# A change to a kernel

A Trainium2 kernel in Tile for eight cores. Each change is traced through the code before it is run; then its result is given, and at the end why.

## The inputs

From the reference program:

~~~python
kernel_name = 'mk_cond_seq_d1_seqx_r2_d9c5c8'
~~~

The reference program's inputs, by name, type and shape, before any split over the cores:

~~~text
x: bfloat16 [2, 2048, 512]
cond_1024: bfloat16 [2, 512]
L0_cond_Wc: bfloat16 [512, 3072]
L0_cond_bc: bfloat16 [3072]
L0_cond_Wq: bfloat16 [512, 512]
L0_cond_bq: bfloat16 [512]
L0_cond_Wk: bfloat16 [512, 512]
L0_cond_bk: bfloat16 [512]
L0_cond_Wv: bfloat16 [512, 512]
L0_cond_bv: bfloat16 [512]
L0_cond_Wo: bfloat16 [512, 512]
L0_cond_bo: bfloat16 [512]
L0_cond_W1: bfloat16 [512, 2048]
L0_cond_b1: bfloat16 [2048]
L0_cond_W2: bfloat16 [2048, 512]
L0_cond_b2: bfloat16 [512]
~~~

## The kernel

This version passes the check below.

~~~python
import contextlib
from concourse import bass, mybir
from concourse.libnrt import (
    TRN2_NUM_CORES_PER_NODE,
    PhysicalAddress,
    get_dma_mask_from_physical,
    logical_to_physical_core_id,
)
from concourse.kernels.custom_comms.operand import DstId, remote_transfer
BF = mybir.dt.bfloat16
F32 = mybir.dt.float32
ALU = mybir.AluOpType
AF = mybir.ActivationFunctionType
ET = mybir.EngineType
NODE = TRN2_NUM_CORES_PER_NODE
GROUPS = [list(range(8))]
S = 2048
H = 512
EPS = 1e-5
LMIN = 1e-26
LMAX = 1e30
BQ = [512, 512, 512, 256, 256]
SL = [0, 1, 2, 3, 3]
RO = [0, 0, 0, 0, 64]
BR = [n // 4 for n in BQ]
NQB = 5
NCH = 4
PLAIN = (0, 1, 2, 3, 4, 5, 8, 12, 13)
PSUM = bass.MemoryType.PSUM
def input_shard_spec():
    return {}
def _phys(arm, rank):
    node_id_4 = arm.node_id_4
    lg = arm.logical % NODE
    return logical_to_physical_core_id(lg - lg % 8 + rank, node_id_4 & 1, trn_type="TRN2")
def _pick(ps, pd, taken, n):
    free = get_dma_mask_from_physical(ps, pd) & ~taken
    mine = [e for e in range(16) if free >> e & 1][:n]
    assert len(mine) == n, (ps, pd, hex(free))
    return sum(1 << e for e in mine)
def kernel(tc, ins, outs):
    nc = tc.nc
    out = outs[0]
    ins = {k: v[(slice(None),) * len(v.shape)] for k, v in ins.items()}
    x = ins["x"].rearrange("b s f -> (b s) f")
    Wc, bc = ins["L0_cond_Wc"], ins["L0_cond_bc"]
    cond = ins["cond_1024"]
    Wq, Wk, Wv, Wo = (ins["L0_cond_W" + n] for n in "qkvo")
    bq, bk, bv, bo = (ins["L0_cond_b" + n] for n in "qkvo")
    W1, b1, W2, b2 = (ins["L0_cond_" + n] for n in ("W1", "b1", "W2", "b2"))
    pid = nc.sync.partition_id()
    bat = nc.sync.snap(pid // 4)
    grp = nc.sync.snap(pid % 4)
    es = contextlib.ExitStack()
    with es:
        es_r = es.enter_context(contextlib.ExitStack())
        es_m = contextlib.ExitStack()
        es_m.enter_context(tc.manual_schedule(engines={ET.PE, ET.Activation, ET.SP, ET.DVE, ET.Pool}))
        cst = es.enter_context(tc.tile_pool(name="cst", bufs=1))
        sm = es.enter_context(tc.tile_pool(name="sm", bufs=6))
        pp = es.enter_context(tc.tile_pool(name="pp", bufs=6))
        yp = es.enter_context(tc.tile_pool(name="yp", bufs=2))
        ps_s = es.enter_context(tc.tile_pool(name="ps_s", bufs=3, space=PSUM))
        ps_a = es.enter_context(tc.tile_pool(name="ps_a", bufs=1, space=PSUM))
        ps_m = es.enter_context(tc.tile_pool(name="ps_m", bufs=1, space=PSUM))
        early = contextlib.ExitStack()
        def T(shape, dt, name):
            return cst.tile(shape, dt, name=name)
        def mm(o, l, r, a, z, **kw):
            nc.tensor.matmul(o, l, r, start=a, stop=z, **kw)
        def bank(shape, dt):
            return ps_m.tile(shape, dt, name="ps")
        kT = [T([128, 512], BF, f"kT{c}") for c in range(NCH)]
        kS = [T([128, 512], BF, f"kS{c}") for c in range(NCH)]
        qT = [T([128, 512], BF, f"qT{c}") for c in range(NCH)]
        qS = [T([128, 512], BF, f"qS{c}") for c in range(NCH)]
        va = [T([128, 4, 4, 33], BF, f"va{c}") for c in range(NCH)]
        xnT = [T([128, 4, 512], BF, f"xnT{c}") for c in range(NCH)]
        wcgf = T([128, 16 * H], BF, "wcg")
        wcg = wcgf[:].rearrange("p (k n) -> p k n", k=4)
        wo = T([128, 4, H], BF, "wo")
        w1 = T([128, 4, 2048], BF, "w1")
        w2 = T([128, 16, H], BF, "w2")
        b1T = T([128, 16], BF, "b1T")
        bcT = T([128, 24], BF, "bcT")
        bcast = T([128, 4, H], BF, "bcast")
        xo = T([128, 4, H], BF, "xo")
        gath = [T([128, 8, H], BF, f"gath{q}") for q in range(3)]
        gath.append([wcgf[:, 2048 * i:2048 + 2048 * i].rearrange("p (a b) -> p a b", a=8) for i in range(2)])
        yall = T([128, 4, 4, 128], BF, "yall")
        bqkv = T([128, 3], BF, "bqkv")
        RL = T([128, 2 * NQB, 4, 2, 1], F32, "RL")
        flg = T([1, 8, 16], F32, "flg")
        nc.gpsimd.memset(RL[:], 1.0)
        onec = T([128, 1], F32, "onec")
        nc.gpsimd.memset(onec[:], 1.0)
        wmk = T([128, 4, 128], BF, "wmk")
        wmq = T([128, 4, 128], BF, "wmq")
        wmv = T([128, 4, 128], BF, "wmv")
        cT = T([128, 4], BF, "cT")
        xs = early.enter_context(tc.tile_pool(name="xs", bufs=16))
        ea = early.enter_context(tc.tile_pool(name="ea", bufs=1))
        xw = early.enter_context(tc.tile_pool(name="xw", bufs=4))
        wca = ea.tile([128, 4, 1024], BF, name="wca")
        wqkv = [ea.tile([128, 4, 128], BF, name=f"w{n}") for n in "qkv"]
        Wcv = Wc.rearrange("(k p) n -> p k n", p=128)
        bcv = bc.rearrange("(j p) -> p j", p=128)
        nc.scalar.dma_start(out=wca[:, :, 0:512], in_=Wcv[:, :, 0:512])
        tiny = T([128, 1], F32, "tiny")
        nc.vector.memset(tiny[:], 0.0)
        nc.scalar.activation(tiny[:], tiny[:], AF.Exp)
        xt = {}
        def load_x(t):
            xt[t] = xs.tile([128, H], BF, name="xx")
            nc.sync.dma_start(out=xt[t][:], in_=x[bass.ds(bat * S + t * 128, 128), :])
        def load_w(i, W):
            nc.sync.dma_start(out=wqkv[i][:], in_=W.rearrange("(k p) n -> p k n", p=128)[:, :, bass.ds(grp * 128, 128)])
        load_x(0)
        nc.sync.dma_start(out=cT[:], in_=cond[bass.ds(bat, 1), :].rearrange("o (k p) -> p (o k)", p=128))
        for t in range(1, 4):
            load_x(t)
        nc.sync.dma_start(out=wca[:, :, 512:1024], in_=Wcv[:, :, 512:1024])
        nc.sync.dma_start(out=bcT[:, 0:8], in_=bcv[:, 0:8])
        load_w(1, Wk)
        load_w(0, Wq)
        for i, bb in ((1, bk), (0, bq), (2, bv)):
            nc.sync.dma_start(out=bqkv[:, i:i + 1], in_=bb[bass.ds(grp * 128, 128)].unsqueeze(1))
        load_x(4)
        load_x(5)
        load_w(2, Wv)
        for t in range(6, 16):
            load_x(t)
        ident = T([128, 128], BF, "ident")
        nc.gpsimd.memset(ident[:], 0.0)
        nc.gpsimd.affine_select(out=ident[:], in_=ident[:], compare_op=ALU.not_equal, fill=1.0,
                                base=0, pattern=[[-1, 128]], channel_multiplier=1)
        mhalf = T([128, 4], F32, "mhalf")
        nc.gpsimd.memset(mhalf[:], -0.5)
        for c in range(NCH):
            nc.gpsimd.memset(va[c][:, :, :, 32:33], 1.0)
        warm = T([128, 512], BF, "warm")
        wps = [ps_a.tile([128, 512], F32, name="acc")]
        def warmup(n):
            ps = wps[0]
            for _ in range(n):
                mm(ps[:], warm[:, 0:128], warm[:], True, True)
        c6T = T([128, 24], F32, "c6T")
        def cond_cols(j0, j1, w, wo_):
            ps = bank([128, 512], F32)
            for j in range(j0, j1):
                for k in range(4):
                    mm(ps[:, j - j0:j - j0 + 1], w[:, k, j * 128 - wo_:(j + 1) * 128 - wo_], sT[:, k:k + 1], k == 0, k == 3)
            nc.vector.tensor_add(c6T[:, j0:j1], ps[:, 0:j1 - j0], bcT[:, j0:j1])
        def stats(src, mv, ro=slice(0, 128)):
            st = sm.tile([128, 6], F32, name="st")
            nc.vector.bn_stats(st[ro], src)
            nc.vector.bn_aggr(mv, st[ro])
        def rstd(mv, rs, n, ro=slice(0, 128)):
            ve = sm.tile([128, 4], F32, name="ve")
            nc.vector.tensor_scalar_add(ve[ro, 0:n], mv, EPS)
            nc.gpsimd.tensor_tensor(rs, ve[ro, 0:n], mhalf[ro, 0:n], op=ALU.pow)
        xnt = {}
        lnp = {}
        def ln_stats(p):
            mv = sm.tile([128, 4, 2], F32, name="mv")
            rs = sm.tile([128, 4], F32, name="rs")
            for i in range(2):
                stats(xt[2 * p + i][:], mv[:, i])
            rstd(mv[:, 0:2, 1], rs[:, 0:2], 2)
            lnp[p] = mv, rs
        def ln_norm(p, e1):
            mv, rs = lnp[p]
            for i, eng in ((0, nc.vector), (1, e1)):
                xnt[2 * p + i] = xw.tile([128, H], BF, name="xn")
                eng.tensor_scalar(xnt[2 * p + i][:], xt[2 * p + i][:], mv[:, i, 0:1], rs[:, i:i + 1],
                                  op0=ALU.subtract, op1=ALU.mult)
        def transposes(pt, t0):
            for i in range(2):
                for k in range(4):
                    nc.tensor.transpose(pt[:, k, i * 128:(i + 1) * 128], xnt[t0 + i][:, k * 128:(k + 1) * 128], ident[:])
        nc.vector.memset(warm[:], 0.0)
        warmup(16)
        mv0 = sm.tile([128, 4, 2], F32, name="mv")
        rs0 = sm.tile([128, 4], F32, name="rs")
        lnp[0] = mv0, rs0
        stats(xt[0][:], mv0[:, 0])
        stats(xt[1][:], mv0[:, 1])
        rstd(mv0[:, 0:2, 1], rs0[:, 0:2], 2)
        ec = T([128, 4], F32, "ec")
        rc = T([128, 4], F32, "rc")
        sT = T([128, 4], BF, "sT")
        def silu_c():
            nc.scalar.activation(ec[:], cT[:], AF.Exp, scale=-1.0)
            nc.vector.tensor_scalar_add(ec[:], ec[:], 1.0)
            nc.vector.reciprocal(rc[:], ec[:])
            nc.vector.tensor_mul(sT[:], rc[:], cT[:])
        silu_c()
        stats(xt[2][:], mv0[:, 2])
        ln_norm(0, nc.vector)
        stats(xt[3][:], mv0[:, 3])
        rstd(mv0[:, 2:4, 1], rs0[:, 2:4], 2)
        lnp[1] = mv0[:, 2:4], rs0[:, 2:4]
        pt0 = ps_s.tile([128, 2, 4, 256], BF, name="sp")
        transposes(pt0[:, 0], 0)
        nc.scalar.activation(xnT[0][:, :, 0:256], pt0[:, 0], AF.Copy)
        warmup(4)
        cond_cols(0, 8, wca, 0)
        sc1 = T([128, 4], F32, "sc1")
        nc.vector.tensor_scalar_add(sc1[:], c6T[:, 4:8], 1.0)
        shb = T([128, 4], BF, "shb")
        nc.vector.tensor_copy(shb[:], c6T[:, 0:4])
        ln_norm(1, nc.vector)
        warmup(2)
        transposes(pt0[:, 1], 2)
        psb = bank([128, 512], F32)
        for i in (1, 0, 2):
            for k in range(4):
                mm(psb[:, i:i + 1], wqkv[i][:, k], shb[:, k:k + 1], k == 0, k == 3)
        cqkv = T([128, 3], F32, "cqkv")
        for k in range(4):
            nc.scalar.activation(wmq[:, k, 0:128], wqkv[0][:, k], AF.Copy, scale=sc1[:, k:k + 1])
        for k in range(4):
            nc.vector.tensor_scalar_mul(wmk[:, k, 0:128], wqkv[1][:, k], sc1[:, k:k + 1])
        nc.vector.tensor_copy(xnT[0][:, :, 256:512], pt0[:, 1])
        nc.vector.tensor_add(cqkv[:], psb[:, 0:3], bqkv[:])
        for k in range(4):
            nc.gpsimd.tensor_scalar_mul(wmv[:, k], wqkv[2][:, k], sc1[:, k:k + 1])
        def proj(ps, w, o, c):
            for k in range(4):
                mm(ps, w[:, k, o:o + 128], xnT[c][:, k], k == 0, k == 3)
        warmup(4)
        pkk = ps_s.tile([128, 2, 512], F32, name="sp")
        pkq = ps_s.tile([128, 2, 512], F32, name="sp")
        proj(pkk[:, 0], wmk, 0, 0)
        proj(pkq[:, 0], wmq, 0, 0)
        ln_stats(2)
        nc.vector.tensor_scalar_add(kT[0][:], pkk[:, 0], cqkv[:, 1:2])
        nc.scalar.activation(qT[0][:], pkq[:, 0], AF.Identity, bias=cqkv[:, 0:1])
        ln_norm(2, nc.vector)
        ln_stats(3)
        half = {}
        def v_proj(c, hf):
            if hf == 0:
                half["v"] = bank([128, 4, 128], F32)
            ps = half["v"]
            for t in range(2 * hf, 2 * hf + 2):
                for k in range(4):
                    mm(ps[:, t], xnT[c][:, k, t * 128:(t + 1) * 128], wmv[:, k], k == 0, k == 3)
            if hf:
                nc.vector.tensor_copy(va[c][:, :, :, 0:32], ps[:].rearrange("p t (h d) -> p t h d", h=4))
        def chunk_T(c, h):
            if c == 1 and h == 1:
                pt = ps_a.tile([128, 4, 256], BF, name="acc")
            else:
                pt = bank([128, 4, 256], BF)
            transposes(pt, c * 4 + 2 * h)
            nc.vector.tensor_copy(xnT[c][:, :, h * 256:(h + 1) * 256], pt[:])
        def dup(dst, src):
            nc.sync.dma_start(out=dst[64:128, :], in_=src[0:64, :])
            nc.sync.dma_start(out=dst[0:64, :], in_=src[64:128, :])
        def chunk_P(w, dst, dS, i, c, hf):
            if hf == 0:
                half["p"] = bank([128, 512], F32)
            ps = half["p"]
            for k in range(2 * hf, 2 * hf + 2):
                mm(ps[:], w[:, k], xnT[c][:, k], k == 0, k == 3)
            if hf:
                nc.vector.tensor_scalar_add(dst[c][:], ps[:], cqkv[:, i:i + 1])
                dup(dS[c], dst[c])
        def chunk_K(c, hf):
            chunk_P(wmk, kT, kS, 1, c, hf)
            if hf:
                load_gates(c)
        def chunk_Q(c, hf):
            chunk_P(wmq, qT, qS, 0, c, hf)
        segs = [(0, [0]), (0, [1]), (1, [0]), (0, [2]), (1, [1]), (0, [3]), (1, [2, 3])]
        segs += [(q, [0, 1, 2, 3]) for q in range(2, NQB)]
        seq = []
        for q, cs in segs:
            step = 1024 // BQ[q]
            kts = range(cs[0] * 4, cs[-1] * 4 + 4, step)
            for pr in range(2):
                seq += [(q, pr, kt, kt == kts[0], kt == kts[-1], (cs[0] > 0, cs[-1] == 3)) for kt in kts]
        NIT = len(seq)
        slots = {}
        ptl = {}
        accs = {}
        accS = [[T([128, 4, 2, 33], F32, f"accS{q}{p}") for p in range(2)] for q in range(2)]
        ys = {}
        def qk_mm(tiles, q, pr, kt, plain):
            n = BQ[q]
            nk = 512 // n
            def qcols(t, r):
                if n == 512:
                    return t[r:r + 32, :]
                return t[r:r + 32, :].rearrange("p (s u c) -> p u s c", u=2, c=64)[:, q - 3]
            for kk in range(nk):
                for odd in range(2):
                    k1 = kt + odd * nk + kk
                    own = (pr == 0) != bool(odd) or plain
                    base = pr * 64 if plain else odd * 64
                    k_, q_ = (kT, qT) if own else (kS, qS)
                    for h in range(2):
                        r = base + h * 32
                        mm(tiles[odd][:, h, kk * n:(kk + 1) * n], k_[k1 // 4][r:r + 32, (k1 % 4) * 128:(k1 % 4 + 1) * 128],
                           qcols(q_[SL[q]], r), True, True, tile_position=(r, 0))
        def emit_qk(j):
            q, pr, kt = seq[j][:3]
            tiles = [ps_s.tile([128, 2, 512], F32, name="sp") for _ in range(2)]
            qk_mm(tiles, q, pr, kt, j in PLAIN)
            slots[j] = tiles
        def emit_exp(j, i):
            p = pp.tile([128, 2, 512], BF, name="p")
            nc.scalar.activation(p[:], slots[j][i][:], AF.Exp, scale=1.0 / 32.0)
            ptl[j, i] = p
        def emit_pv(j):
            q, pr, kt0, first, last, (cont, fin) = seq[j]
            ns = BQ[q] // 128
            nk = 4 // ns
            if first:
                accs[0] = ps_a.tile([128, 512], F32, name="acc")
            acc = accs[0][:, 0:264].rearrange("p (s h d) -> p s h d", s=4, h=2)
            for i in range(2):
                p = ptl.pop((j, i))
                for kk in range(nk):
                    kt = kt0 + i * nk + kk
                    for h in range(2):
                        for s in range(ns):
                            mm(acc[:, s, h], p[:, h, (kk * ns + s) * 128:(kk * ns + s + 1) * 128], va[kt // 4][:, kt % 4, pr * 2 + h],
                               first and i == 0 and kk == 0 and h == 0 and s == 0, last and i == 1 and kk == nk - 1,
                               skip_group_check=True)
            if not last:
                return
            src = acc
            if not fin or cont:
                src = accS[q][pr]
                if cont:
                    nc.vector.tensor_add(src[:], acc, src[:])
                else:
                    nc.vector.tensor_copy(src[:], acc)
                if not fin:
                    return
            if q not in ys:
                ys[q] = yp.tile([128, 4, 4, 32], BF, name="y")
            y = ys[q]
            rl = RL[:, 2 * q + pr, 0:ns]
            nc.vector.reciprocal(rl, src[:, 0:ns, :, 32:33])
            nc.vector.tensor_mul(y[:, 0:ns, pr * 2:pr * 2 + 2], src[:, 0:ns, :, 0:32], rl.broadcast_to([128, ns, 2, 32]))
        st = {}
        def y_T(q):
            ns = BQ[q] // 128
            if q == NQB - 1:
                pt = ps_s.tile([128, 2, 8, 128], BF, name="sp")[:, 0, 0:4]
            else:
                pt = bank([128, 4, 128], BF)
            for s in range(ns):
                nc.tensor.transpose(pt[:, s], ys[q][:, s].rearrange("p h d -> p (h d)"), ident[:])
            yT = yp.tile([128, 512], BF, name="yT")
            nc.vector.tensor_scalar_add(yT[:, 0:BQ[q]].rearrange("p (s f) -> p s f", f=128), pt[:, 0:ns], cqkv[:, 2:3])
            exchange(q, yT)
        def exchange(q, yT):
            tcc = st["cc"]
            arr = tcc.sems[q]
            R = BR[q]
            for arm in tc.SwitchCoreId([ET.Pool], n=4 * NODE):
                rank = arm.logical % 8
                me = arm.pa.phys
                taken = 0
                trs = []
                for s in range(4):
                    pd = _phys(arm, rank // 4 * 4 + s)
                    m = _pick(me, pd, taken, 4)
                    taken |= m
                    pa = PhysicalAddress.from_phys(pd)
                    trs.append(remote_transfer(dst_ids=[DstId(rid=arm.pa.rid, pnc=pa.pnc)], dma_engine_mask=m,
                                               remote_sem=arr.sem, src=yT[:, s * R:(s + 1) * R], dst=yall[:, SL[q], rank % 4, RO[q]:RO[q] + R]))
                tcc.remote_dma_fused(trs)
            tcc.wait_inc(arr, 16, acquire=[yall[:, SL[q], :, RO[q]:RO[q] + R]])
        def gather(q, ot, h0, n, sem):
            tcc = st["cc"]
            g = gath[q][h0 // 256] if n == 256 else gath[q]
            arr = tcc.sems[sem]
            inc = tcc.remote_dma_broadcast_einops(g[:], ot, remote_sem=arr, repeat="R p f -> S p R f")
            tcc.wait_inc(arr, inc, acquire=[g[:]])
            for b in range(2):
                nc.sync.dma_start(out=out[b, q * 512:q * 512 + 512, h0:h0 + n].rearrange("(s p) f -> p s f", p=128),
                                  in_=g[:, b * 4:b * 4 + 4])
        def mlp(q):
            d = st.setdefault("d34", {}) if q >= 3 else {}
            wk = st["wk"]
            R = BR[q]
            sl = SL[q]
            ro = slice(RO[q], RO[q] + R)
            al = slice(0, RO[q] + R)
            def wo_mm(i, ps=None):
                if i == 0:
                    d["wops"] = bank([128, 512], F32) if ps is None else ps
                ps = d["wops"]
                st["open"] = i == 0
                if q == 4 and i == 0:
                    mm(ps[al], ident[:], xo[:, sl], True, False)
                for g in range(2 * i, 2 * i + 2):
                    mm(ps[al], yall[:, sl, g, al], wo[:, g], g == 0 and q < 4, g == 3)
                if i == 0:
                    return
                if q < 3:
                    d["x1"] = wk.tile([128, H], F32, name="x1")
                elif q == 3:
                    d["x1"] = T([128, H], F32, "x1l")
                if q < 4:
                    x1 = d["x1"]
                    nc.vector.tensor_add(x1[ro], ps[ro], xo[ro, sl])
                else:
                    x1 = ps
                mv = sm.tile([128, 4, 2], F32, name="mv")
                rs = sm.tile([128, 4], F32, name="rs")
                stats(x1[ro], mv[ro, 0], ro)
                rstd(mv[ro, 0:1, 1], rs[ro, 0:1], 1, ro)
                d["mv"] = mv, rs
            def norm2():
                x1, (mv, rs) = d["x1"] if q < 4 else d["wops"], d["mv"]
                if q < 4:
                    d["xn"] = wk.tile([128, H], BF, name="xn2")
                xn = d["xn"]
                nc.vector.tensor_scalar(xn[ro], x1[ro], mv[ro, 0, 0:1], rs[ro, 0:1], op0=ALU.subtract, op1=ALU.mult)
            def add_b2():
                x1 = d["x1"]
                nc.vector.tensor_add(x1[ro], (x1 if q < 4 else d["wops"])[ro], gbias[ro, 1])
            d["add_b2"] = add_b2
            def tr():
                xn = d["xn"]
                if q == NQB - 1:
                    pts = [ps_s.tile([128, 2, 8, 128], BF, name="sp") for _ in range(2)]
                    pt = [pts[k % 2][:, 0, k // 2, al] for k in range(4)]
                else:
                    pt_ = bank([128, 4, 128], BF)
                    pt = [pt_[:, k, al] for k in range(4)]
                for k in range(4):
                    nc.tensor.transpose(pt[k], xn[al, k * 128:(k + 1) * 128], ident[al, al])
                if q == NQB - 1:
                    xm = d["xm"] = [wk.tile([128, 128], BF, name=f"xm{k}")[:, 0:R] for k in range(4)]
                else:
                    xm_ = wk.tile([128, 4, 128], BF, name="xm")
                    xm = d["xm"] = [xm_[:, k, 0:R] for k in range(4)]
                for k in range(4):
                    if q == NQB - 1 and k % 2:
                        nc.scalar.activation(xm[k], pt[k][:, ro], AF.Identity, scale=st["sc2"][:, k:k + 1], bias=c6T[:, 12 + k:13 + k])
                        continue
                    nc.vector.tensor_scalar(xm[k], pt[k][:, ro], st["sc2"][:, k:k + 1], c6T[:, 12 + k:13 + k], op0=ALU.mult, op1=ALU.add)
                if q < 4:
                    d["hb"] = wk.tile([128, 16, 128], F32, name="hb")
            def w1_mm(i, ph=None):
                m4 = i // 2
                if i % 2 == 0:
                    d["ph"] = bank([128, 4, 128], F32) if ph is None else ph.rearrange("p (m t) -> p m t", m=4)
                ph = d["ph"]
                st["open"] = i % 2 == 0
                for mmi in range(2 * (i % 2), 2 * (i % 2) + 2):
                    m = m4 * 4 + mmi
                    for k in range(4):
                        mm(ph[:, mmi, 0:R], w1[:, k, m * 128:(m + 1) * 128], d["xm"][k], k == 0, k == 3)
                if i % 2 == 0:
                    return
                nc.vector.tensor_tensor(d["hb"][:, m4 * 4:m4 * 4 + 4, ro], ph[:, :, 0:R],
                                        b1T[:, m4 * 4:m4 * 4 + 4].unsqueeze(2).broadcast_to([128, 4, R]), op=ALU.add)
            def gelu(a, z):
                if "hT" not in d:
                    d["hT"] = wk.tile([128, 16, 128], BF, name="hT")
                nc.scalar.activation(d["hT"][:, a:z, ro], d["hb"][:, a:z, ro], AF.Gelu)
            def w2_mm(i, n, po=None):
                if i == 0:
                    d["po"] = bank([128, 512], F32) if po is None else po
                st["open"] = i < n - 1
                for m in range(16 * i // n, 16 * (i + 1) // n):
                    mm(d["po"][:], d["hT"][:, m], w2[:, m], m == 0, m == 15)
                if i == n - 1:
                    ot = wk.tile([128, H], BF, name="ot")
                    nc.vector.tensor_add(ot[:], d["po"][:], d["x1"][:])
                    glist.append((q, ot[:]))
            def w2_tail(hf):
                c = slice(hf * 256, hf * 256 + 256)
                po = ps_s.tile([128, 2, 512], F32, name="sp")
                for m in range(16):
                    mm(po[:, 0, 0:256], d["hT"][:, m], w2[:, m, c], m == 0, m == 15)
                ot = wk.tile([128, 256], BF, name=f"ot{hf}")
                nc.vector.tensor_add(ot[:], po[:, 0, 0:256], d["x1"][:, c])
                gather(3, ot[:], hf * 256, 256, NQB + 3 + hf)
            st["w2_tail"] = w2_tail
            return wo_mm, tr, w1_mm, gelu, w2_mm, norm2, d["add_b2"]
        wl = {}
        out_rows = out[:, :, :].rearrange("b s f -> (b s) f")
        W1v = W1.rearrange("(k p) n -> p k n", p=128)
        W2v = W2.rearrange("(k p) n -> p k n", p=128)
        def load_gates(i):
            if i == 0:
                nc.sync.dma_start(out=wcg[:, :, 0:1024], in_=Wcv[:, :, 1024:2048])
            elif i == 1:
                nc.sync.dma_start(out=wcg[:, :, 1024:2048], in_=Wcv[:, :, 2048:3072])
                nc.sync.dma_start(out=bcT[:, 8:24], in_=bcv[:, 8:24])
                for i_, src in enumerate((bc[1024:1536], bc[2560:3072], bo, b2)):
                    nc.sync.dma_start(out=bcast[:, i_], in_=src.unsqueeze(0).broadcast_to([128, H]))
            elif i == 2:
                nc.sync.dma_start(out=wo[:], in_=Wo.rearrange("(k p) n -> p k n", p=128))
                nc.sync.dma_start(out=w1[:, :, 0:1024], in_=W1v[:, :, 0:1024])
            else:
                for q in range(4):
                    nc.sync.dma_start(out=xo[:, q], in_=x[bass.ds(bat * S + q * 512 + grp * 128, 128), :])
                nc.sync.dma_start(out=b1T[:], in_=b1.rearrange("(j p) -> p j", p=128))
                nc.sync.dma_start(out=w1[:, :, 1024:2048], in_=W1v[:, :, 1024:2048])
        def load_w2():
            for a in range(2):
                nc.sync.dma_start(out=w2[:, a * 8:a * 8 + 8], in_=W2v[:, a * 8:a * 8 + 8])
        gb = T([128, 2, H], BF, "gb")
        gbias = T([128, 2, H], BF, "gbias")
        sTb = T([128, 4, 128], BF, "sTb")
        nc.gpsimd.tensor_copy(sTb[:], sT[:].unsqueeze(2).broadcast_to([128, 4, 128]))
        def cond2():
            cond_cols(12, 20, wcg, 1024)
            sc2 = st["sc2"] = T([128, 4], F32, "sc2")
            nc.vector.tensor_scalar_add(sc2[:], c6T[:, 16:20], 1.0)
        def gate(i, hf):
            c0 = (0, 1536)[i]
            if hf == 0:
                half["g"] = bank([128, 512], F32)
            ps = half["g"]
            for k in range(2 * hf, 2 * hf + 2):
                mm(ps[:], sTb[:, k], wcg[:, k, c0:c0 + H], k == 0, k == 3)
            if hf == 0:
                return
            nc.vector.tensor_add(gb[:, i], ps[:], bcast[:, i])
            nc.vector.tensor_mul(gbias[:, i], gb[:, i], bcast[:, 2 + i])
        def scale_wo(k):
            nc.vector.tensor_mul(wo[:, k], wo[:, k], gb[:, 0])
        def add_xo(q):
            nc.vector.tensor_add(xo[:, q], xo[:, q], gbias[:, 0])
        def scale_w2(a):
            nc.vector.tensor_mul(w2[:, a], w2[:, a], gb[:, 1])
        forced = {}
        def at(it, fn, *a):
            forced.setdefault(it, []).append((fn, a))
        at(0, chunk_T, 1, 0)
        at(0, chunk_T, 1, 1)
        at(1, chunk_K, 1, 0)
        at(1, chunk_K, 1, 1)
        for it, fn, *a in ((2, v_proj, 1), (4, chunk_Q, 1), (6, chunk_T, 2), (8, chunk_K, 2), (10, v_proj, 2),
                           (12, chunk_T, 3), (14, chunk_K, 3), (16, v_proj, 3), (18, gate, 0), (20, gate, 1),
                           (22, chunk_Q, 2), (26, chunk_Q, 3)):
            at(it, fn, *a, 0)
            at(it + 1, fn, *a, 1)
        at(11, load_w2)
        at(25, y_T, 0)
        at(24, cond2)
        for k in range(4):
            at(20 + k, scale_wo, k)
        for q in range(4):
            at(21 + q, add_xo, q)
        for k in range(16):
            at(22 + k, scale_w2, k)
        pend = []
        def bg(start, gap, cost, fn, *a):
            pend.append((start, gap, cost, fn, a))
        def open_late():
            early.close()
            st["wk"] = es.enter_context(tc.tile_pool(name="wk", bufs=2))
            st["cc"] = es_m.enter_context(tc.collective(replica_groups=GROUPS, shared_outs=[yall[:], flg[:]] + [g[:] for g in gath[:-1] + gath[-1]], sems=2 * NQB + 2))
        ms = {}
        def add_mlp(q, start):
            def first():
                ms[q] = mlp(q)
                ms[q][0](0)
            bg(start, 1, 0.53, first)
            bg(0, 0, 0.53, lambda: ms[q][0](1))
            bg(0, 1, 0.0, lambda: ms[q][5]())
            bg(0, 1, 0.3, lambda: ms[q][1]())
            for m4 in range(8):
                if m4 == 6:
                    bg(0, 0, 0.0, lambda: ms[q][6]())
                bg(0, 1 if m4 == 0 else 0, 0.53 if q < 3 else 0.3, lambda m4=m4: ms[q][2](m4))
            def last():
                for q_ in (0, 1):
                    ms[q_][3](0, 8)
                    ms[q_][3](8, 16)
                for i in range(8):
                    ms[0][4](i, 8)
            if q == 1:
                bg(0, 1, 1.0, last)
                for i in range(8):
                    bg(0, 1 if i == 0 else 0, 0.53, lambda i=i: ms[1][4](i, 8))
        add_mlp(0, 28)
        add_mlp(1, 36)
        add_mlp(2, 51)
        add_mlp(3, 59)
        emit_qk(0)
        dup(kS[0], kT[0])
        dup(qS[0], qT[0])
        load_gates(0)
        v_proj(0, 0)
        v_proj(0, 1)
        ln_norm(3, nc.vector)
        after = {2: [(ln_stats, 4)], 3: [(ln_norm, 4), (ln_stats, 5)], 4: [(ln_norm, 5)],
                 6: [(ln_stats, 6)], 7: [(ln_norm, 6)], 10: [(ln_stats, 7)], 11: [(ln_norm, 7)]}
        glist = []
        def try_g(j):
            if glist and not (ylist and j >= min(ylist[0][0], 64) - 4):
                q, ot = glist.pop(0)
                gather(q, ot, 0, H, NQB + q)
        ylist = [(33, 1), (49, 2), (57, 3)]
        def try_y(j):
            if ylist and j >= ylist[0][0] and not st.get("open"):
                y_T(ylist.pop(0)[1])
                return 0.3
            return 0.0
        def check_range():
            rl = RL[:].rearrange("p a b c o -> p (a b c o)")
            n = 2 * NQB * 8
            g1 = T([128, n], F32, "g1")
            nc.vector.tensor_scalar(g1[:], rl, 1.0 / LMAX, None, op0=ALU.is_ge)
            g2 = T([128, n], F32, "g2")
            nc.vector.scalar_tensor_tensor(g2[:], rl, 1.0 / LMIN, g1[:], op0=ALU.is_le, op1=ALU.mult)
            g3 = sm.tile([128, 1], F32, name="g3")
            nc.vector.tensor_reduce(g3[:], g2[:], axis=mybir.AxisListType.X, op=ALU.add)
            st["g3"] = g3, n
        def check_send():
            g3, n = st["g3"]
            pf = st["pf"] = ps_s.tile([128, 2, 512], F32, name="sp")
            mm(pf[0:1, 0, 0:1], g3[:], onec[:], True, True)
        def check_bcast():
            pf = st["pf"]
            fs = T([1, 16], F32, "fs")
            nc.vector.tensor_copy(fs[:], pf[0:1, 0, 0:1].broadcast_to([1, 16]))
            tcc = st["cc"]
            arr = tcc.sems[2 * NQB + 1]
            inc = tcc.remote_dma_broadcast_einops(flg[:], fs[:], remote_sem=arr, repeat="R p f -> S p R f")
            tcc.wait_inc(arr, inc, acquire=[flg[:]])
        def check_read():
            n = st["g3"][1]
            tot = T([1, 1], F32, "tot")
            nc.vector.tensor_reduce(tot[:], flg[:, :, 0], axis=mybir.AxisListType.X, op=ALU.add)
            flag = st["flag"] = T([1, 1], mybir.dt.int32, "flag")
            nc.vector.tensor_scalar(flag[:], tot[:], 8.0 * 128 * n, None, op0=ALU.not_equal)
        def dummy(j, cols):
            while cols < (1150 if j > 24 else 700):
                mm(accs[0][:, 264:512], warm[:, 0:128], warm[:, 0:248], False, False, skip_group_check=True)
                cols += 248
        cols_of = {chunk_T: 1024, chunk_K: 1024, chunk_Q: 1024, v_proj: 1024, gate: 1024, y_T: 512}
        last_it = -10
        spent = 0.0
        def run_one(j):
            nonlocal last_it, spent
            _, _, cost, fn, a = pend.pop(0)
            fn(*a)
            last_it = j
            spent += cost
            return cost
        for j in range(NIT + 1):
            if j < NIT:
                emit_exp(j, 0)
            if j + 1 < NIT:
                emit_qk(j + 1)
            if j < NIT:
                emit_exp(j, 1)
            spent = max(spent - (1.05 if j < 58 else 1.5), -0.2)
            work = 0.0
            if st.get("open") and pend and pend[0][1] == 0 and spent < 0.35:
                work += run_one(j)
            fcols = sum(cols_of.get(fn, 0) for fn, _ in forced.get(j, ()))
            if 1 <= j < NIT and seq[j - 1][4]:
                ready = pend and j >= pend[0][0] and j - last_it >= pend[0][1] and spent < 0.35
                dummy(j - 1, fcols + (work + (pend[0][2] if ready else 0)) * 1930)
            if j >= 1:
                emit_pv(j - 1)
            for fn, a in forced.get(j, ()):
                fn(*a)
            for fn, p in after.get(j, ()):
                if fn is ln_norm:
                    fn(p, nc.gpsimd if p > 3 else nc.vector)
                else:
                    fn(p)
            if j == 24:
                open_late()
            try_g(j)
            y_ = try_y(j)
            work += y_
            spent += y_
            while pend and j >= pend[0][0] and j - last_it >= pend[0][1] and spent < 0.35:
                work += run_one(j)
                y_ = try_y(j)
                work += y_
                spent += y_
            if 0 < j < NIT and not seq[j - 1][4]:
                dummy(j - 1, fcols + work * 1930)
        y_T(NQB - 1)
        check_range()
        nc.scalar.activation(tiny[:], tiny[:], AF.Gelu)
        for i in range(4):
            ms[2][3](4 * i, 4 * i + 4)
        po2 = ps_a.tile([128, 512], F32, name="acc")
        for i in range(2):
            ms[2][4](i, 8, po2)
        for _, _, _, fn, a in pend:
            fn(*a)
        ms[3][3](0, 8)
        ms[3][3](8, 16)
        wo_mm, tr, w1_mm, gelu, w2_mm, norm2, add_b2 = mlp(NQB - 1)
        for i in range(2, 4):
            ms[2][4](i, 8)
        wo_mm(0)
        wo_mm(1)
        for i in range(4, 7):
            ms[2][4](i, 8)
        norm2()
        ms[2][4](7, 8)
        while glist:
            q, ot = glist.pop(0)
            gather(q, ot, 0, H, NQB + q)
        check_send()
        wps[0] = po2
        tr()
        add_b2()
        check_bcast()
        warmup(2)
        for m4 in range(4):
            ph = ps_s.tile([128, 2, 512], F32, name="sp")[:, 0]
            w1_mm(2 * m4, ph)
            w1_mm(2 * m4 + 1)
        for m4 in range(4):
            gelu(m4 * 4, m4 * 4 + 4)
        w2_tail = st["w2_tail"]
        w2_tail(0)
        w2_tail(1)
        check_read()
        es_m.close()
        def slow_path():
            wk = st["wk"]
            X = mybir.AxisListType.X
            wca2 = gath[0][:].rearrange("p a b -> p (a b)").rearrange("p (k n) -> p k n", k=4)
            ybuf = [gath[1][:].rearrange("p a b -> p (a b)"), gath[2][:].rearrange("p a b -> p (a b)")]
            nc.sync.dma_start(out=wcg, in_=Wcv[:, :, 1024:3072])
            nc.sync.dma_start(out=wca2, in_=Wcv[:, :, 0:1024])
            nc.sync.dma_start(out=bcT[:, 0:24], in_=bcv[:, 0:24])
            nc.sync.dma_start(out=wo[:], in_=Wo.rearrange("(k p) n -> p k n", p=128))
            nc.sync.dma_start(out=w2[:], in_=W2v)
            cv = T([128, 4], F32, "cv")
            pbuf = xo[:, 0:4].rearrange("p a (b c) -> p (a b) c", c=128)
            pT = yall[:, 0:4].rearrange("p a b c -> p (a b) c")
            qt = T([128, 128], BF, "qt")
            with tc.For_i(0, 2, 1) as b:
                nc.sync.dma_start(out=cT[:], in_=cond[bass.ds(b, 1), :].rearrange("o (k p) -> p (o k)", p=128))
                silu_c()
                cond_cols(0, 8, wca2, 0)
                cond_cols(12, 20, wcg, 1024)
                nc.vector.tensor_scalar_add(sc1[:], c6T[:, 4:8], 1.0)
                nc.vector.tensor_scalar_add(st["sc2"][:], c6T[:, 16:20], 1.0)
                nc.vector.tensor_copy(shb[:], c6T[:, 0:4])
                nc.vector.tensor_copy(sTb[:], sT[:].unsqueeze(2).broadcast_to([128, 4, 128]))
                for i, c0 in enumerate((0, 1536)):
                    ps = bank([128, 512], F32)
                    for k in range(4):
                        mm(ps[:], sTb[:, k], wcg[:, k, c0:c0 + H], k == 0, k == 3)
                    nc.vector.tensor_add(gb[:, i], ps[:], bcast[:, i])
                for c in range(NCH):
                    with tc.For_i(0, 4, 1) as t:
                        xx = wk.tile([128, H], BF, name="ot")
                        nc.sync.dma_start(out=xx[:], in_=x[bass.ds(b * S + c * 512 + t * 128, 128), :])
                        mv = sm.tile([128, 4, 2], F32, name="mv")
                        rs = sm.tile([128, 4], F32, name="rs")
                        stats(xx[:], mv[:, 0])
                        rstd(mv[:, 0:1, 1], rs[:, 0:1], 1)
                        xn = wk.tile([128, H], BF, name="xn2")
                        nc.vector.tensor_scalar(xn[:], xx[:], mv[:, 0, 0:1], rs[:, 0:1], op0=ALU.subtract, op1=ALU.mult)
                        pt = bank([128, 4, 128], BF)
                        for k in range(4):
                            nc.tensor.transpose(pt[:, k], xn[:, k * 128:(k + 1) * 128], ident[:])
                        nc.vector.tensor_copy(xnT[c][:, :, bass.ds(t * 128, 128)], pt[:])
                with tc.For_i(0, 4, 1) as g:
                    for i, (W, bb, w) in enumerate(((Wq, bq, wmq), (Wk, bk, wmk), (Wv, bv, wmv))):
                        nc.sync.dma_start(out=w[:], in_=W.rearrange("(k p) n -> p k n", p=128)[:, :, bass.ds(g * 128, 128)])
                        nc.sync.dma_start(out=bqkv[:, i:i + 1], in_=bb[bass.ds(g * 128, 128)].unsqueeze(1))
                    psb2 = bank([128, 512], F32)
                    for i, w in enumerate((wmq, wmk, wmv)):
                        for k in range(4):
                            mm(psb2[:, i:i + 1], w[:, k], shb[:, k:k + 1], k == 0, k == 3)
                    nc.vector.tensor_add(cqkv[:], psb2[:, 0:3], bqkv[:])
                    nc.vector.tensor_copy(cv[:, bass.ds(g, 1)], cqkv[:, 2:3])
                    for w in (wmq, wmk, wmv):
                        for k in range(4):
                            nc.vector.tensor_scalar_mul(w[:, k], w[:, k], sc1[:, k:k + 1])
                    for c in range(NCH):
                        for w, dst, i in ((wmk, kT, 1), (wmq, qT, 0)):
                            ps = bank([128, 512], F32)
                            proj(ps[:], w, 0, c)
                            nc.vector.tensor_scalar_add(dst[c][:], ps[:], cqkv[:, i:i + 1])
                        ps = bank([128, 4, 128], F32)
                        for t in range(4):
                            for k in range(4):
                                mm(ps[:, t], xnT[c][:, k, t * 128:(t + 1) * 128], wmv[:, k], k == 0, k == 3)
                        nc.vector.tensor_copy(va[c][:, :, :, 0:32], ps[:].rearrange("p t (h d) -> p t h d", h=4))
                    for c in range(NCH):
                        with tc.For_i(0, 4, 1) as t:
                            nc.vector.tensor_copy(qt[:], qT[c][:, bass.ds(t * 128, 128)])
                            for h in range(4):
                                r = h * 32
                                sps = [ps_s.tile([128, 2, 512], F32, name="sp") for _ in range(2)]
                                for j in range(4):
                                    mm(sps[j // 2][:, j % 2], qt[r:r + 32, :], kT[j][r:r + 32, :],
                                       True, True, tile_position=(r, 0))
                                m2 = sm.tile([128, 4], F32, name="m2")
                                for j in range(2):
                                    nc.vector.reduce_max(m2[:, j:j + 1], sps[j][:].rearrange("p a b -> p (a b)"), axis=X)
                                nc.vector.tensor_tensor(m2[:, 2:3], m2[:, 0:1], m2[:, 1:2], op=ALU.max)
                                nc.vector.tensor_scalar_mul(m2[:, 3:4], m2[:, 2:3], -1.0 / 32.0)
                                for j in range(2):
                                    nc.scalar.activation(pbuf[:, j * 8:j * 8 + 8], sps[j][:].rearrange("p a (c d) -> p (a c) d", d=128),
                                                         AF.Exp, scale=1.0 / 32.0, bias=m2[:, 3:4])
                                for j in range(2):
                                    pt = bank([128, 8, 128], BF)
                                    for kt in range(8):
                                        nc.tensor.transpose(pt[:, kt], pbuf[:, j * 8 + kt], ident[:])
                                    nc.vector.tensor_copy(pT[:, j * 8:j * 8 + 8], pt[:])
                                acc = ps_a.tile([128, 512], F32, name="acc")
                                for kt in range(16):
                                    mm(acc[:, 0:33], pT[:, kt], va[kt // 4][:, kt % 4, h], kt == 0, kt == 15)
                                rl = sm.tile([128, 1], F32, name="rlf")
                                nc.vector.reciprocal(rl[:], acc[:, 32:33])
                                nc.vector.tensor_scalar_mul(
                                    ybuf[c // 2][:, bass.ds(t * 512 + g * 128 + ((c % 2) * 2048 + h * 32), 32)],
                                    acc[:, 0:32], rl[:])
                for hf in range(2):
                    with tc.For_i(0, 8, 1) as t:
                        xx = wk.tile([128, H], BF, name="ot")
                        nc.sync.dma_start(out=xx[:], in_=x[bass.ds(b * S + hf * 1024 + t * 128, 128), :])
                        yc = wk.tile([128, H], BF, name="xn2")
                        nc.vector.tensor_copy(yc[:], ybuf[hf][:, bass.ds(t * 512, 512)])
                        pt = bank([128, 4, 128], BF)
                        for k in range(4):
                            nc.tensor.transpose(pt[:, k], yc[:, k * 128:(k + 1) * 128], ident[:])
                        xm = wk.tile([128, 4, 128], BF, name="xm")
                        for k in range(4):
                            nc.vector.tensor_scalar_add(xm[:, k], pt[:, k], cv[:, k:k + 1])
                        ps = bank([128, 512], F32)
                        for k in range(4):
                            mm(ps[:], xm[:, k], wo[:, k], k == 0, k == 3)
                        x1 = wk.tile([128, H], F32, name="x1")
                        nc.vector.tensor_add(x1[:], ps[:], bcast[:, 2])
                        nc.vector.tensor_mul(x1[:], x1[:], gb[:, 0])
                        nc.vector.tensor_add(x1[:], x1[:], xx[:])
                        mv = sm.tile([128, 4, 2], F32, name="mv")
                        rs = sm.tile([128, 4], F32, name="rs")
                        stats(x1[:], mv[:, 0])
                        rstd(mv[:, 0:1, 1], rs[:, 0:1], 1)
                        xn = wk.tile([128, H], BF, name="xn2")
                        nc.vector.tensor_scalar(xn[:], x1[:], mv[:, 0, 0:1], rs[:, 0:1], op0=ALU.subtract, op1=ALU.mult)
                        pt = bank([128, 4, 128], BF)
                        for k in range(4):
                            nc.tensor.transpose(pt[:, k], xn[:, k * 128:(k + 1) * 128], ident[:])
                        xm = wk.tile([128, 4, 128], BF, name="xm")
                        for k in range(4):
                            nc.vector.tensor_scalar(xm[:, k], pt[:, k], st["sc2"][:, k:k + 1], c6T[:, 12 + k:13 + k],
                                                    op0=ALU.mult, op1=ALU.add)
                        hb = wk.tile([128, 16, 128], F32, name="hb")
                        for m4 in range(4):
                            ph = bank([128, 4, 128], F32)
                            for i in range(4):
                                for k in range(4):
                                    m = m4 * 4 + i
                                    mm(ph[:, i], w1[:, k, m * 128:(m + 1) * 128], xm[:, k], k == 0, k == 3)
                            nc.vector.tensor_tensor(hb[:, m4 * 4:m4 * 4 + 4], ph[:],
                                                    b1T[:, m4 * 4:m4 * 4 + 4].unsqueeze(2).broadcast_to([128, 4, 128]), op=ALU.add)
                        hT = wk.tile([128, 16, 128], BF, name="hT")
                        nc.scalar.activation(hT[:], hb[:], AF.Gelu)
                        po = bank([128, 512], F32)
                        for m in range(16):
                            mm(po[:], hT[:, m], w2[:, m], m == 0, m == 15)
                        o1 = wk.tile([128, H], F32, name="x1")
                        nc.vector.tensor_add(o1[:], po[:], bcast[:, 3])
                        nc.vector.tensor_mul(o1[:], o1[:], gb[:, 1])
                        ot = wk.tile([128, H], BF, name="ot")
                        nc.vector.tensor_add(ot[:], o1[:], x1[:])
                        nc.sync.dma_start(out=out_rows[bass.ds(b * S + hf * 1024 + t * 128, 128), :], in_=ot[:])
        rv = nc.values_load(st["flag"][0:1, 0:1], min_val=0, max_val=1)
        with tc.If(rv != 0):
            slow_path()
~~~

## The check

Each version is built for the chip and then run in the instruction-level simulator with its race detector on. The run must end, and the outputs must be finite and agree with the reference within bounds. A version can fail by a data race, a semaphore race, a deadlock, NaN or inf, wrong values, a read of memory that it has not written, or a refusal by the build. The simulator fills memory that was never written with NaN and refuses most reads of bytes that still belong to an earlier tile. Tile gives a tile its slot at its first write; tiles of one tag take their slots in the order in which the code first writes them, while other ready work may be reordered; a deadlock over slots is found when the kernel is built. The race detector takes semaphore waits and drains, with what follows from them, as order. Queue order serves between TensorE's matmuls and transposes, except in the row-tile case below; on another engine it does not order a compute instruction's write after an earlier compute instruction's read, whatever the distance. It also counts as data races, when nothing orders them, two engines on one PSUM bank and 32-partition quadrant, reads included; two matmuls from different row tiles of one tiling mode into one bank and quadrant; and two Pool instructions in which different Q7 cores both read or both write the same 16 partitions, the cores being counted from each operand's start partition. A wait on an engine's compute instruction covers its earlier compute instructions. Most reads of SBUF or PSUM bytes last written under another tensor's name are refused, padding included.

## Change 1, to the kernel above

~~~diff
--- before.py
+++ after.py
@@ -386,7 +386,11 @@
                 nc.sync.dma_start(out=out[b, q * 512:q * 512 + 512, h0:h0 + n].rearrange("(s p) f -> p s f", p=128),
                                   in_=g[:, b * 4:b * 4 + 4])
         def mlp(q):
-            d = st.setdefault("d34", {}) if q >= 3 else {}
+            d = {}
+            if q == 3:
+                st["d34"] = d
+            elif q == 4:
+                d = {k: st["d34"][k] for k in ("x1", "xn", "hb")}
             wk = st["wk"]
             R = BR[q]
             sl = SL[q]
@@ -422,6 +426,11 @@
                 if q < 4:
                     d["xn"] = wk.tile([128, H], BF, name="xn2")
                 xn = d["xn"]
+                if q == 4:
+                    nb = sm.tile([128, 4], F32, name="ve")
+                    nc.vector.tensor_scalar(nb[ro, 0:1], mv[ro, 0, 0:1], rs[ro, 0:1], -1.0, op0=ALU.mult, op1=ALU.mult)
+                    nc.scalar.activation(xn[ro], x1[ro], AF.Identity, scale=rs[ro, 0:1], bias=nb[ro, 0:1])
+                    return
                 nc.vector.tensor_scalar(xn[ro], x1[ro], mv[ro, 0, 0:1], rs[ro, 0:1], op0=ALU.subtract, op1=ALU.mult)
             def add_b2():
                 x1 = d["x1"]
@@ -469,13 +478,13 @@
                 nc.scalar.activation(d["hT"][:, a:z, ro], d["hb"][:, a:z, ro], AF.Gelu)
             def w2_mm(i, n, po=None):
                 if i == 0:
-                    d["po"] = bank([128, 512], F32) if po is None else po
+                    d["po"] = bank([128, 512], F32)[:] if po is None else po
                 st["open"] = i < n - 1
                 for m in range(16 * i // n, 16 * (i + 1) // n):
-                    mm(d["po"][:], d["hT"][:, m], w2[:, m], m == 0, m == 15)
+                    mm(d["po"], d["hT"][:, m], w2[:, m], m == 0, m == 15)
                 if i == n - 1:
                     ot = wk.tile([128, H], BF, name="ot")
-                    nc.vector.tensor_add(ot[:], d["po"][:], d["x1"][:])
+                    nc.vector.tensor_add(ot[:], d["po"], d["x1"][:])
                     glist.append((q, ot[:]))
             def w2_tail(hf):
                 c = slice(hf * 256, hf * 256 + 256)
@@ -486,7 +495,7 @@
                 nc.vector.tensor_add(ot[:], po[:, 0, 0:256], d["x1"][:, c])
                 gather(3, ot[:], hf * 256, 256, NQB + 3 + hf)
             st["w2_tail"] = w2_tail
-            return wo_mm, tr, w1_mm, gelu, w2_mm, norm2, d["add_b2"]
+            return wo_mm, tr, w1_mm, gelu, w2_mm, norm2, d["add_b2"], d
         wl = {}
         out_rows = out[:, :, :].rearrange("b s f -> (b s) f")
         W1v = W1.rearrange("(k p) n -> p k n", p=128)
@@ -659,7 +668,7 @@
                 emit_qk(j + 1)
             if j < NIT:
                 emit_exp(j, 1)
-            spent = max(spent - (1.05 if j < 58 else 1.5), -0.2)
+            spent = max(spent - (1.05 if j < 58 else 2.0), -0.2)
             work = 0.0
             if st.get("open") and pend and pend[0][1] == 0 and spent < 0.35:
                 work += run_one(j)
@@ -694,17 +703,12 @@
         nc.scalar.activation(tiny[:], tiny[:], AF.Gelu)
         for i in range(4):
             ms[2][3](4 * i, 4 * i + 4)
-        po2 = ps_a.tile([128, 512], F32, name="acc")
-        for i in range(2):
+        wops = ps_a.tile([128, 512], F32, name="acc")
+        po2 = ps_s.tile([128, 2, 512], F32, name="sp")[:, 0]
+        wo_mm, tr, w1_mm, gelu, w2_mm, norm2, add_b2, d4 = mlp(NQB - 1)
+        for i in range(4):
             ms[2][4](i, 8, po2)
-        for _, _, _, fn, a in pend:
-            fn(*a)
-        ms[3][3](0, 8)
-        ms[3][3](8, 16)
-        wo_mm, tr, w1_mm, gelu, w2_mm, norm2, add_b2 = mlp(NQB - 1)
-        for i in range(2, 4):
-            ms[2][4](i, 8)
-        wo_mm(0)
+        wo_mm(0, wops)
         wo_mm(1)
         for i in range(4, 7):
             ms[2][4](i, 8)
@@ -714,7 +718,12 @@
             q, ot = glist.pop(0)
             gather(q, ot, 0, H, NQB + q)
         check_send()
-        wps[0] = po2
+        for _, _, _, fn, a in pend:
+            fn(*a)
+        ms[3][3](0, 8)
+        ms[3][3](8, 16)
+        d4["hT"] = st["d34"]["hT"]
+        wps[0] = bank([128, 512], F32)
         tr()
         add_b2()
         check_bcast()
~~~

### Trace

Step 1. The hunks in order.
- `mlp`: the dict shared by q=3 and q=4 splits. q=3 stores its own in `st["d34"]`; q=4 copies "x1", "xn", "hb".
- `norm2`, q=4: a new DVE `tensor_scalar` into an `sm` tile of tag "ve", then an ACT Identity from PSUM `wops` rows 64:128 into `xn[ro]`, in place of the DVE subtract and multiply.
- `w2_mm`: `d["po"]` becomes an AP.
- `mlp` returns `d` as an eighth item.
- The drain of `spent` goes from 1.5 to 2.0 for j >= 58.
- Tail: `wops` takes the `ps_a` tag "acc", `po2` a `ps_s` slot. `mlp(4)` is called before the leftover `pend` is run, and `pend` and the q=3 gelus move behind `check_send()`. `d4["hT"]` is copied, and `wps[0]` becomes a `ps_m` bank.

Step 2. Do the keys in `{k: st["d34"][k] for k in ("x1", "xn", "hb")}` exist at the call? "hb" is made in q=3's `tr`, a `pend` item, so the schedule must be run. The segments give 6*4 + 8 = 32 iterations, q=2 gives 16, q=3 and q=4 give 8 each, so NIT = 64 and j runs to 64.
With mlp(0) and mlp(1) costing 5.6 and 10.8 against 1.05 per iteration from j=28 and j=36, both are done near j=48.
mlp(2): j=51 runs both `wo_mm` halves (spent 0.86); 52 norm2; 53 tr; 54 w1 0 and 1; 55 w1 2 and 3; 56 w1 4, with w1 5 at 56 or 57; y_T(3) about 57; 58 add_b2 and w1 6, 7.
mlp(3), start 59: 59 both `wo_mm` halves; 60 norm2; 61 tr; 62 w1 0, 1 (spent 0.1, 0.4); 63 w1 2, 3; 64 w1 4, 5. So `tr` is traced three iterations before the loop ends, and all three keys are present. The leftovers are add_b2, w1 6 and w1 7. After 58 each drain reaches the -0.2 clamp under 1.5 as well, so the constant hardly moves anything.

Step 3. Do the split dicts lose something? The q=4 closures use d4: "wops" and "mv" come from its own `wo_mm`, "xm" from `tr`, "ph" from `w1_mm`, and "hT" from `d4["hT"] = st["d34"]["hT"]`, executed after `ms[3][3](0, 8)` creates it and before q=4's `gelu`. `if "hT" not in d` is then false, and both halves fill one tile: columns 0:64 by q=3, 64:128 by q=4. `w2_tail` reads `d["hT"]` and `d["x1"]`. `st["w2_tail"]` was last set by mlp(4), so it holds d4. `ms[q][6]` is still `add_b2`, since the new item was appended. The split is also needed: the late q=3 w1 6 and 7 use their own "ph" and "xm".

Step 4. x1 and xn contents. Rows 0:64 of x1 come from q=3's `wo_mm(1)`, then its `add_b2` in the flushed `pend`. Rows 64:128 come from q=4's `add_b2`, which is `tensor_add(x1[ro], wops[ro], gbias[ro, 1])`. The q=3 add comes before `w2_tail`. `tr` for q=4 transposes `xn[al]`, all 128 rows: 0:64 by q=3's norm2, 64:128 by the new ACT write. Every byte is written under the tile's own name.

Step 5. The new arithmetic. nb = mean * rs * -1, and ACT computes rs*x + nb = (x - mean)*rs, the same normalization. `mv`, `rs` and `nb` are fp32, and all start at partition 64, so a DVE op with two SBUF inputs has them start in one quadrant. Scale and bias as per-partition operands on a PSUM input are what the Trainium skill's page on ScalarE activation tables allows, and the output goes to SBUF in bf16. Only column 0 of `nb` is read, rows 64:128, just as written. Tag "ve" has six slots and old holders end at their Pool `pow`, so a slot is free.

Step 6. Two engines now read the `wops` bank: does anything order them? DVE's `bn_stats` reads it first. ACT needs `nb`, which DVE makes after the Pool `pow`, itself fed from the statistics, so ACT starts afterwards. The later DVE reader is `add_b2`. Before it on the DVE queue, `tr` does `tensor_scalar(xm[0], pt[0]...)`, which waits for the PE transpose of `xn[al]`, which waits for the ACT write of `xn[64:128]`. So ACT's read has completed when `add_b2` begins. The Trainium skill's PSUM page makes read against read in one bank and quadrant a collision, and this chain keeps the two apart. Inside `tr`, odd k goes to ACT on `pts[1]` and even k to DVE on `pts[0]`, in different banks.

Step 7. Accumulation groups. `po2` and `wops` are interleaved: w2 m=0..7 into `po2`, then both `wo_mm` halves into `wops`, then m=8..15. They lie in separate slots, `ps_s` against `ps_a`, so the `start` of the identity matmul on `wops` clears no bit of `po2`. In `w2_mm`, `bank(...)[:]` and `[:, 0]` both give a [128, 512] AP, and no `[:]` is left on it that could change the shape.

Step 8. Slots and deadlock. `ps_a`: the last `accs[0]` reader is the DVE work of `emit_pv(63)`; then `wops` takes it, held until `add_b2`.
`ps_s`, three slots, first writes in order: y_T(4)'s pt, po2, pf, pts0, pts1, four ph, two po. The first three need slots that the j=63 exps freed. pts0 needs pt's slot, freed by the DVE add into yT. pts1 needs po2's, freed by the DVE add into `ot` right behind m=14, 15. ph0 needs a slot that is free at the latest once `tr`'s DVE `tensor_scalar` ops have read pts0, and these precede any DVE consumer of ph0. Every release is issued before the operation that needs it, and no release depends on a later PE instruction.
`ps_m`: w1 6 and 7 take a bank, and the DVE add into hb ends it. `warmup(2)` then writes the new bank once traced, with no reader; `tr` and `w1_mm` for q=4 use `ps_s`. If a `ph` were open across the loop's end, nothing between would ask for `ps_m`, since `wo_mm` and `w2_mm` are handed their banks.

Step 9. Queue order. ACT: q=2 gelus, the new Identity, q=3 gelus, odd-k Identities, q=4 gelus. The Identity waits on `wo_mm(1)`, hence on `exchange(4)`, issued in `y_T(4)` ahead of all this. The second q=3 gelu waits on hb from w1 6, 7, which follow `check_send` on PE and need nothing from the later ACT work. Pool: exchange(4), q=4's `pow`, gather(2), the flag broadcast; the relative order of remote sends and their semaphores is unchanged.

Step 10. Weighing. No fault closes on the failing side. The missing-key suspicion has three iterations to spare. The riskiest new access is ACT's PSUM read of `wops` beside DVE's `add_b2`, closed by the transposes of `xn[al]` that stand before `tr`'s first DVE op. Small doubts remain over unseen builder behaviour. The forecast is a pass.

Verdict before the run: it passes the check (chance of passing: 87 in 100).

### Result

The version passed the check.

## Why change 1 passed

A near version deadlocked:

~~~text
concourse.bass_interp.DeadlockException: Deadlock detected!
Tile ps_5708 (needed by I-5709, InstMatmult from kernel.py::70) is waiting for a slot of tag 'ps' (without tag= or offset=, a tile's tag is its name) of pool 'ps_m' (bufs=1); all of that tag's slots are held by ps_5674.
If the tiles on a line above must be live at the same time, raise bufs= for their tag or give some of them another tag.
Core 0, ins I-5710, InstMatmult from kernel.py::70 deadlocked waiting for instruction I-5709, InstMatmult from kernel.py::70 to start in instruction I-5710
[cut]
~~~

From that version to this one:

~~~diff
--- before.py
+++ after.py
@@ -479,11 +479,11 @@
             def w2_mm(i, n, po=None):
                 if i == 0:
-                    d["po"] = bank([128, 512], F32) if po is None else po
+                    d["po"] = bank([128, 512], F32)[:] if po is None else po
                 st["open"] = i < n - 1
                 for m in range(16 * i // n, 16 * (i + 1) // n):
-                    mm(d["po"][:], d["hT"][:, m], w2[:, m], m == 0, m == 15)
+                    mm(d["po"], d["hT"][:, m], w2[:, m], m == 0, m == 15)
                 if i == n - 1:
                     ot = wk.tile([128, H], BF, name="ot")
-                    nc.vector.tensor_add(ot[:], d["po"][:], d["x1"][:])
+                    nc.vector.tensor_add(ot[:], d["po"], d["x1"][:])
                     glist.append((q, ot[:]))
             def w2_tail(hf):
@@ -704,9 +704,10 @@
         for i in range(4):
             ms[2][3](4 * i, 4 * i + 4)
-        po2 = ps_a.tile([128, 512], F32, name="acc")
+        wops = ps_a.tile([128, 512], F32, name="acc")
+        po2 = ps_s.tile([128, 2, 512], F32, name="sp")[:, 0]
         wo_mm, tr, w1_mm, gelu, w2_mm, norm2, add_b2, d4 = mlp(NQB - 1)
         for i in range(4):
             ms[2][4](i, 8, po2)
-        wo_mm(0)
+        wo_mm(0, wops)
         wo_mm(1)
         for i in range(4, 7):
@@ -723,5 +724,5 @@
         ms[3][3](8, 16)
         d4["hT"] = st["d34"]["hT"]
-        wps[0] = po2
+        wps[0] = bank([128, 512], F32)
         tr()
         add_b2()
~~~

The easiest place to break was `ps_m`, which has one slot (`bufs=1`). q=4's `wops` stays live from `wo_mm(0, wops)` until `add_b2`, which reads `d["wops"]`. Between them the flushed `pend` runs q=3's `w1_mm(6)`, whose `d["ph"] = bank([128, 4, 128], F32)` takes a `ps_m` slot. `wops = ps_a.tile([128, 512], F32, name="acc")` keeps the two apart, and `po2` therefore moves to `ps_s`.

The near version wrote `wo_mm(0)`, so `wops` was itself a `bank`. Its message says a matmul's tile `ps_5708` waits for tag 'ps' of `ps_m`, held by `ps_5674`. The message does not name them further, but by the code they are q=3's `ph` and q=4's `wops`, the only two `bank` tiles in the near version's tail. The holder's release needs `add_b2`, which sits on DVE behind `tr`, whose transposes sit on PE behind the waiting matmul: a cycle.

In the kernel before the change the line `wo_mm(0)` also used `bank`, but the whole `pend` was flushed before it, and no `ps_m` tile was asked for up to `add_b2`. Moving the flush removed that protection.

The deciding rule, from the message and the code: a one-slot tag cannot serve a new tile while the old tile's last reader stands behind the new tile's first write. The build found it, so no program reached a chip.

The trace in hindsight. The forecast was right. Step 8 decided it: `wops` in `ps_a` until `add_b2`, w1 6 and 7 alone in `ps_m`, and "`wo_mm` and `w2_mm` are handed their banks". It did not spell out the cycle that a `ps_m` `wops` would close.

Two statements are false, without effect on the verdict. Step 3 calls the split of the dict needed for q=3's late w1 6 and 7, but q=4's `tr` and `w1_mm`, which set "xm" and "ph", come only after the flush, so in this order a shared dict would have served. Step 8 has the j=63 exps free the slots of the first three `ps_s` tiles, but there are only two such exps; the third slot is freed by the second exp of j=62. Recounted: 24 + 8 + 16 + 8 + 8 = 64 iterations; q=3's `tr` falls at 61; add_b2, w1 6 and w1 7 are left over. Step 2's 58 for q=2's w1 6 depends on rounding at 56 and could be 57, which changes nothing later.

The pass settles, for the checker, the doubt about the builder in step 10 and the order of the two `wops` readers in step 6.

To carry over. When leftover work is moved behind a tile's first write, list every request for that tile's tag up to its last reader; with one slot, and the engine's order fixed as by `tc.manual_schedule` here, any request in between whose queue carries, behind it, work the last reader needs is a deadlock.
